# A change to a kernel

A Trainium2 kernel in raw Bass. Each change is traced through the code before it is run; then its result is given, and at the end why.

## The inputs

From the reference program:

~~~python
kernel_name = 'mk_cond_resid_d4_seqx_r8_154bd7'
~~~

The reference program's inputs, by name, type and shape:

~~~text
x: float32 [128, 32, 256]
itok_B_0_7: int32 [128]
itok_B_1_198: int32 [128]
itok_Bx257_0_4111: int32 [128, 257]
itok_B_37_3939: int32 [128]
itok_B_0_6: int32 [128]
L0_cond_weights: float32 [8, 32, 32]
L1_cond_weights: float32 [200, 32, 32]
L2_cond_Wq: float32 [256, 256]
L2_cond_Wk: float32 [128, 256]
L2_cond_Wv: float32 [128, 256]
L2_cond_Wo: float32 [256, 256]
L2_cond_q_norm_scale: float32 [32]
L2_cond_k_norm_scale: float32 [32]
L2_cond_k_blocks: float32 [4112, 4, 16, 32]
L2_cond_v_blocks: float32 [4112, 4, 16, 32]
L3_cond_W: float32 [256, 256]
L3_cond_A: float32 [8, 16, 256]
L3_cond_Bm: float32 [8, 256, 16]
L3_cond_scalings: float32 [8]
~~~

## The kernel

This version passes the check below. Parts that the changes do not touch are left out, as marked.

~~~python
from contextlib import ExitStack
import numpy as np
import concourse.bass as bass
from concourse import mybir
ALU = mybir.AluOpType
ACT = mybir.ActivationFunctionType
F32 = mybir.dt.float32
BF16 = mybir.dt.bfloat16
I32 = mybir.dt.int32
AX_X = mybir.AxisListType.X
P = 128
SEQS = 128
ROWS = 32
FEAT = 256
TILES = 32
PAIRS = TILES // 2
SPT = 4
HEADS, KVH, HD = 8, 4, 32
BLOCK = 16
BLKW = KVH * BLOCK * HD
NBLOCKS = 16 * 257
SLOTS = 257
WINDOW = 128
WB = 11
WS = WB
SPG = 8
GROUPS = SEQS // SPG
GR = SPG * WS
GP = 96
KEYS = WB * BLOCK
MAIN = 128
REST = KEYS - MAIN
DUO = 2 * KEYS + 16
P_AT = (0, KEYS + 16, DUO, DUO + KEYS + 16)
V_AT = (0, 64, 32, 96)
ENT = 3 * SEQS
FIRST_ENT = WINDOW // BLOCK
SKIP = 8192
ADAPTERS, RANK = 8, 16
INTS = 3 + SLOTS + 2 * SEQS + TILES
FLOATS = ADAPTERS + 2 * HD
HALF = TILES // 2
LEAD = PAIRS
SCAT = 4
UNITS = 4
COUPLES = SEQS // 2
CPG = SPG // 2
KV = 2 * KVH * HD
W_PARTS = (1024, 512, 512, 256, 256)
NEG = -1.0e30
EPS = 1e-6
MAGIC = 12582912.0
TWO_PI = 6.283185307179586
# ... lines 54 to 56 left out
class Chain:
    def __init__(self, engine, sem):
        self.engine, self.sem, self.base, self.n = engine, sem, 0, 0
    def mark(self, instruction):
        instruction.then_inc(self.sem, 1)
        self.n += 1
    def wait(self):
        self.engine.wait_ge(self.sem, self.base + self.n)
    def link(self, instruction):
        self.mark(instruction)
        self.wait()
    def start(self, base):
        self.base, self.n = base, 0
def spread(ap, axis, n):
    ap = ap.unsqueeze(axis)
    shape = list(ap.shape)
    shape[axis] = n
    return ap.broadcast_to(shape)
def drop(ap):
    return ap.rearrange("p o n -> p (o n)")
def wait_from(engine, sem, value):
    if isinstance(value, int) and value <= 0:
        return
    engine.wait_ge(sem, value)
def build(nc, x, ints, floats, w0, w1, weights, kv, out):
    with ExitStack() as ctx:
        ctx.enter_context(nc.allow_non_contiguous_dma(reason="index columns and adapter factors"))
        def sb(name, shape, dt=F32):
            return ctx.enter_context(nc.sbuf_tensor(name, shape, dt))
        def sem(name):
            return ctx.enter_context(nc.semaphore(name))
        def dram(name, shape, dt=F32):
            return nc.dram_tensor(name, shape, dt).ap()
        d_mix = dram("mix_scratch", [2, SEQS, ROWS * ROWS])
        d_new = dram("new_scratch", [ENT * BLOCK, 2 * KVH * HD])
        xres = sb("xres", [P, TILES, FEAT])
# ... lines 93 to 101 left out
        wqkvT, woT, w3T, laT = (wts[:, a:a + n].rearrange("p (c n) -> p c n", c=2) for a, n in zip(w_at[:4], W_PARTS))
        lbT = wts[:, w_at[4]:]
# ... lines 104 to 109 left out
        admask = sb("admask", [P, SEQS])
# ... lines 111 to 117 left out
        def tmp(n, dt=F32):
            a = q1[:, used[0]:used[0] + n]
            used[0] += n
            return a if dt == F32 else a.bitcast(dt)
# ... lines 122 to 183 left out
        probT = rp[:, 1536:1536 + 1536].rearrange("p (a n) -> p a n", a=2)
        qs = rp[:, 3456:3456 + 512].rearrange("p (a n) -> p a n", a=2)
        negm = sb("negm", [P, 2, KVH])
        sums = sb("sums", [P, 2, KVH])
        rinv = sb("rinv", [P, 2, KVH])
        e1 = early[:].rearrange("p a b n -> p (a b n)")
        oT = e1[:, 256:512].rearrange("p (u n) -> p u n", u=2)
        x3T = e1[:, 512:768]
        xam = e1[:, 768:896]
        ys = e1[:, 896:1408].rearrange("p (a n) -> p a n", a=2)
        psS = ctx.enter_context(nc.psum_tensor("score_banks", [P, KVH, 512], F32))
        psP = [ctx.enter_context(nc.psum_tensor(f"probT_bank{i}", [P, 512], F32)) for i in range(2)]
        psK = ctx.enter_context(nc.psum_tensor("keys_bank", [P, 512], F32))
        psZ = ctx.enter_context(nc.psum_tensor("out_bank", [P, 512], F32))
        psX1, psX2, psKV = [psS[:, 0], psS[:, 1]], [psS[:, 2], psS[:, 3]], [psP[0], psP[1], psK, psZ]
        psQ, psQT = [psS[:, k] for k in range(4)], [psK, psZ]
        headsT = psP[1][:, 256:384]
        blk_bc, row_ps, win_ps = psZ[:, 0:ENT], psK[:, 0:TILES], psK[0:GR, 64:64 + 2 * GROUPS]
        s = {n: sem(n) for n in (
            "ld_idx", "ld_scales", "ld_w", "ld_x", "ld_x_rest", "consts", "bounds", "mix_gather", "mix_eye", "mix_store", "mix_load0", "mix_load1",
            "mix_zero", "blank_st", "ent_sel", "ent_bc", "row_sel", "row_bc", "row_in", "win_sel", "win_bc", "win_in", "ent_idx", "angles", "trig", "tables",
            "blk_in0", "blk_in1", "blk_st0", "blk_st1", "pool_chain", "dve_chain",
            "l0", "x1", "l1", "x2", "kv", "square", "sumsq", "root", "norm", "vcopy", "krow",
            "q", "qsquare", "qsumsq", "qroot", "qnorm", "roped", "qt", "qte",
# ... lines 208 to 214 left out
        s_out = [s["out0"], s["out1"]]
# ... lines 216 to 219 left out
        X_FIRST = 8
# ... lines 221 to 224 left out
        def mix_in(engine, half, l):
            rows = d_mix[l].rearrange("(t b) (c d) -> b c t d", b=SPT, d=ROWS)
            at = slice(HALF * half, HALF * half + HALF)
            for b in range(SPT):
                engine.dma_start(mixing[32 * b:32 * b + 32, l, at, 32 * b:32 * b + 32], rows[b][:, at, :]
                                 ).then_inc(s_mix_load[half], 16)
        block = ctx.enter_context(nc.Block())
        @block.sync
        def _(sp):
            sp.dma_start(idx, ints).then_inc(s["ld_idx"], 16)
            sp.dma_start(scales[:], floats).then_inc(s["ld_scales"], 16)
            x_rows = x.rearrange("(t b) c f -> (b c) t f", b=SPT)
            sp.dma_start(d_new_blocks[1], kvflat[0:SEQS]).then_inc(s["blank_st"], 16)
            sp.dma_start(xres[:, 0:X_FIRST, :], x_rows[:, 0:X_FIRST, :]).then_inc(s["ld_x"], 16)
            sp.wait_ge(s["mix_eye"], 1)
            sp.dma_start(d_mix.rearrange("l b n -> b l n"), mix_raw).then_inc(s["mix_store"], 16)
            sp.wait_ge(s["mix_zero"], 2)
            sp.wait_ge(s["mix_store"], 16)
            mix_in(sp, 0, 0)
            sp.dma_start(xres[:, X_FIRST:HALF, :], x_rows[:, X_FIRST:HALF, :]).then_inc(s["ld_x_rest"], 16)
            mix_in(sp, 1, 0)
            sp.dma_start(xres[:, HALF:TILES, :], x_rows[:, HALF:TILES, :]).then_inc(s["ld_x_rest"], 16)
            sp.dma_start(wts[:], weights).then_inc(s["ld_w"], 16)
            for k in range(2):
                sp.wait_ge(s_blk_in[k], 16)
                sp.dma_start(d_new_blocks[2 * k], copied[k]).then_inc(s_blk_st[k], 16)
            def store(m, par):
                sp.wait_ge(s["y"], m + 1)
                sp.dma_start(out.rearrange("(t b) c f -> t (b c) f", b=SPT)[bass.ds(m, 1)].rearrange("t p f -> p (t f)"),
                             ys[:, par, :]).then_inc(s_out[par], 16)
            def values_out(grp, par):
                sp.wait_ge(s_raw[par], (grp - par) * 8 + 16)
                sp.wait_ge(s_patched[par], (grp - par) * 8 + 16)
                sp.dma_start(d_val[bass.ds(grp, 1)].rearrange("o (r t) n -> (o r) t n", t=BLOCK),
                             kvbuf[0:GP, par, :].rearrange("p (t k n) -> p k t n", t=BLOCK, k=2)[:, 1]
                             ).then_inc(s_v_out[par], 16)
            def values_in(grp, par, first):
                sp.wait_ge(s_v_out[par], (grp - par) * 8 + 16)
                if not first:
                    sp.wait_ge(s["pv"], grp * CPG - CPG)
                else:
                    sp.wait_ge(s["v_zero"], 1)
                keys = d_val[bass.ds(grp, 1)][:, 0:GR * BLOCK].rearrange("o (b k) n -> k (o b) n", b=SPG)
                sp.dma_start(vnat[:, par, :, 0, :], keys[0:MAIN]).then_inc(s_v_main[par], 16)
                for a in range(2):
                    sp.dma_start(vnat[64 * a:64 * a + REST, par, :, 1, 64 * a:64 * a + 64], keys[MAIN:KEYS, :, 64 * a:64 * a + 64]
                                 ).then_inc(s_v_rest[par], 16)
            def step(grp, par):
                values_out(grp, par)
                if not (isinstance(grp, int) and grp == 2):
                    store(grp * 2 - 5, 1)
                store(grp * 2 - 4, 0)
                values_in(grp, par, False)
            for grp in range(2):
                values_out(grp, grp)
                values_in(grp, grp, True)
            step(2, 0)
            step(3, 1)
            with sp.Fori(2, GROUPS // 2) as two:
                step(two * 2, 0)
                step(two * 2 + 1, 1)
            for m in range(TILES - 5, TILES):
                store(m, m % 2)
            sp.wait_ge(s_out[0], 16 * TILES // 2)
            sp.wait_ge(s_out[1], 16 * TILES // 2)
        @block.gpsimd
        def _(pool):
            ch = Chain(pool, s["pool_chain"])
            g = nc.gpsimd
            kw = dict(allow_small_or_imprecise_dtypes=True)
            g.iota(rel, pattern=[[1, SLOTS]], base=0, channel_multiplier=0, **kw)
# ... lines 296 to 316 left out
            for l, w in ((0, w0), (1, w1)):
                g.indirect_dma_start(mix_raw[:, l, :], None, w.rearrange("n c d -> n (c d)"),
                                     bass.IndirectOffsetOnAxis(ap=mixi[:, l:l + 1], axis=0),
                                     bounds_check=w.shape[0] - 1, oob_is_err=False).then_inc(s["mix_gather"], 16)
            g.memset(winidx[:].rearrange("p k g -> p (k g)"), SKIP).then_inc(s["no_rows"], 1)
            pool.wait_ge(s["mix_gather"], 32)
            g.tensor_scalar(mix_raw[:, :, ::ROWS + 1], mix_raw[:, :, ::ROWS + 1], 1.0, None, ALU.add).then_inc(s["mix_eye"], 1)
            def entry_gather(k):
                g.indirect_dma_start(copied[k], None, kvflat,
                                     bass.IndirectOffsetOnAxis(ap=enti[:, 2 * k:2 * k + 1], axis=0),
                                     bounds_check=NBLOCKS - 1, oob_is_err=False).then_inc(s_blk_in[k], 16)
            def gate():
                ch.wait()
                ch.mark(g.tensor_tensor(gates[0:1, 0:1], gates[0:1, 1:2], gates[0:1, 2:3], ALU.add))
            def scatter(n):
                pool.wait_ge(s["krow"], n // 2 + 1)
                pool.wait_ge(s["vcopy"], n // 2 + 1)
                g.indirect_dma_start(d_new, bass.IndirectOffsetOnAxis(ap=rowidx[:, n:n + 1], axis=0),
                                     newrows[:, n, :], None, bounds_check=ENT * BLOCK - 1, oob_is_err=False
                                     ).then_inc(s_scat[n // (TILES // SCAT)], 16)
            def hidden(c, slot, first):
                if not first:
                    pool.wait_ge(s["negmax"], c * 4 - 12)
                ch.mark(g.tensor_copy(boundc[:, slot, :], bounds[:, :, bass.ds(c, 1)].rearrange("p k o -> p (k o)")))
                gate()
                for at, of, k, op in ((0, slice(0, MAIN), 0, ALU.is_lt), (MAIN, slice(MAIN, KEYS), 1, ALU.is_gt),
                                      (KEYS, slice(0, MAIN), 0, ALU.is_lt)):
                    n = of.stop - of.start
                    g.tensor_scalar(hide[:, slot, at:at + n], kpos[:, of], boundc[:, slot, k:k + 1], NEG, op, ALU.mult
                                    ).then_inc(s["hide"], 1)
            def tile_in(m, par, first):
                if not first:
                    pool.wait_ge(s["scores"], m * 2 - 2)
                g.tensor_copy(qs[:, par, :], qtres[:, bass.ds(m, 1), :].rearrange("p o n -> p (o n)")).then_inc(s["tile_in"], 1)
                for k in range(2):
                    hidden(m * 2 + k, 2 * par + k, first)
            def columns(grp, par):
                ch.link(g.tensor_copy(wincol[:, par, :], winidx[:, :, bass.ds(grp, 1)].rearrange("p k o -> p (k o)")))
                gate()
            def from_cache(grp, par):
                g.indirect_dma_start(kvbuf[0:GP, par, :], None, kvflat,
                                     bass.IndirectOffsetOnAxis(ap=wincol[:, par, 0:1], axis=0),
                                     bounds_check=NBLOCKS - 1, oob_is_err=False).then_inc(s_raw[par], 16)
            def from_patched(grp, par):
                pool.wait_ge(s_raw[par], (grp - par) * 8 + 16)
                gate()
                g.indirect_dma_start(kvbuf[0:GP, par, :], None, d_patched,
                                     bass.IndirectOffsetOnAxis(ap=wincol[:, par, 1:2], axis=0),
                                     bounds_check=ENT - 1, oob_is_err=False).then_inc(s_patched[par], 16)
            def fetch(grp, par):
                pool.wait_ge(s["unit"], grp * UNITS - UNITS)
                pool.wait_ge(s_v_out[par], (grp - par) * 8)
                columns(grp, par)
                from_cache(grp, par)
# ... lines 371 to 374 left out
            pool.wait_ge(s["win_in"], 1)
            pool.wait_ge(s["l1"], PAIRS)
            for grp in range(2):
                columns(grp, grp)
# ... lines 379 to 391 left out
            for grp in range(2):
                from_patched(grp, grp)
            pool.wait_ge(s["roped"], PAIRS)
            pool.wait_ge(s["qte"], PAIRS)
            pool.wait_ge(s["bounds"], 4)
            for m in range(2):
# ... lines 398 to 400 left out
            def part3(grp, par):
                tile_in(grp * 2 - 4, 0, False)
                fetch(grp, par)
                tile_in(grp * 2 - 3, 1, False)
                from_patched(grp, par)
# ... lines 406 to 416 left out
        def _(act):
# ... lines 418 to 427 left out
            def x1_out(i):
                act.wait_ge(s["l0"], i + 1)
                wait_from(act, s["l1"], i - 1)
                a.copy(x1s[:, i % 2, :], psX1[i % 2]).then_inc(s["x1"], 1)
            def x2_out(i):
                act.wait_ge(s["l1"], i + 1)
                a.copy(xres[:, 2 * i:2 * i + 2, :].rearrange("p t f -> p (t f)"), psX2[i % 2]).then_inc(s["x2"], 1)
            def squares(i):
                act.wait_ge(s["kv"], i + 1)
                if i == 0:
                    act.wait_ge(s_blk_st[1], 16)
                wait_from(act, s["sumsq"], i - 1)
                a.activation(sq[:, i % 2, 0:256].rearrange("p (t n) -> p t n", t=2),
                             psKV[i % 4][:, :].rearrange("p (t n) -> p t n", t=2)[:, :, 0:P], ACT.Square).then_inc(s["square"], 1)
            def value_rows(i):
                if i == 0:
                    act.wait_ge(s["win_in"], 1)
                a.copy(newrows[:, 2 * i:2 * i + 2, P:256],
                       psKV[i % 4][:, :].rearrange("p (t n) -> p t n", t=2)[:, :, P:256]).then_inc(s["vcopy"], 1)
            def root(i):
                act.wait_ge(s["sumsq"], i + 1)
                wait_from(act, s["norm"], i - 1)
                a.activation(sd[:, i % 2, 0:8], ss[:, i % 2, 0:8], ACT.Sqrt, bias=epsb[:], scale=1.0 / HD).then_inc(s["root"], 1)
            def q_squares(i):
                act.wait_ge(s["q"], i + 1)
                wait_from(act, s["qsumsq"], i - 1)
                if i == 0:
                    act.wait_ge(s["sumsq"], PAIRS)
                a.activation(sq[:, i % 2, :], psQ[i % 4], ACT.Square).then_inc(s["qsquare"], 1)
            def q_root(i):
                act.wait_ge(s["qsumsq"], i + 1)
                wait_from(act, s["qnorm"], i - 1)
                a.activation(sd[:, i % 2, :], ss[:, i % 2, :], ACT.Sqrt, bias=epsb[:], scale=1.0 / HD).then_inc(s["qroot"], 1)
            def qT_out(i):
                act.wait_ge(s["qt"], i + 1)
                act.wait_ge(s_scat[2 * i // (TILES // SCAT)], 16 * TILES // SCAT)
                a.copy(qtres[:, 2 * i:2 * i + 2, :].rearrange("p o (b u t) -> p u (o b) t", u=2, b=SPT),
                       psQT[i % 2][:, :].rearrange("p (u b t) -> p u b t", u=2, t=ROWS)).then_inc(s["qte"], 1)
            x1_out(0)
            for i in range(1, LEAD):
# ... lines 468 to 486 left out
            def unit_out(grp, par, u):
                act.wait_ge(s["unit"], grp * UNITS + (u + 1))
                if not (isinstance(grp, int) and grp < 2):
                    act.wait_ge(s["scores"], grp * CPG - CPG)
                a.copy(kT[:, par, :, 4 * u:4 * u + 4], psK[:, 0:4 * GR].rearrange("p (o r) -> p r o", o=4)).then_inc(s["unite"], 1)
            def exps(c, par, half):
                for h in (2 * half, 2 * half + 1):
                    act.wait_ge(s["negmax"], c * 4 + (h + 1))
                    ins = a.activation(prob[:, par, P_AT[h]:P_AT[h] + KEYS], prob[:, par, P_AT[h]:P_AT[h] + KEYS], ACT.Exp,
                                       bias=negm[:, par, h:h + 1], scale=-1.0, accum_out=sums[:, par, h:h + 1])
                ins.then_inc(s["expd"], 1)
            def probT_out(c, par):
                act.wait_ge(s["pt0"], c + 1)
                if not (isinstance(c, int) and c < 2):
                    act.wait_ge(s["pv"], c - 1)
                a.copy(probT[:, par, 0:512], psP[0][:, :]).then_inc(s["pte0"], 1)
            def heads_out(c, par, m):
                act.wait_ge(s["pv"], c + 1)
                if par == 0:
                    wait_from(act, s["wo"], m)
                a.copy(oT[:, :, 64 * par:64 * par + 64].rearrange("p u (s t) -> p u s t", s=2),
                       headsT.rearrange("p (s u t) -> p u s t", s=2, u=2)).then_inc(s["ote"], 1)
            def y_out(m, par):
                act.wait_ge(s["l3"], m + 1)
                if not (isinstance(m, int) and m < 2):
                    act.wait_ge(s_out[par], (m - par) * 8)
                a.copy(ys[:, par, :], psZ[:, 0:256]).then_inc(s["y"], 1)
            def period(o, k):
                known = isinstance(o, int)
                c, m, par = o * 8 + k, o * 4 + k // 2, k % 2
                first, last = known and c == 0, known and c == COUPLES - 1
                group = o * 2 + k // CPG + 1
                units = k % CPG < 2 and not (known and group >= GROUPS)
                if par == 0 and not (known and m < 2):
                    y_out(m - 2, (k // 2) % 2)
                if not first:
                    heads_out(c - 1, 1 - par, m)
                if not last:
                    exps(c + 1, 1 - par, 0)
                if units:
                    unit_out(group, (k // CPG + 1) % 2, 2 * (k % CPG))
                if not last:
                    exps(c + 1, 1 - par, 1)
                probT_out(c, par)
                if units:
                    unit_out(group, (k // CPG + 1) % 2, 2 * (k % CPG) + 1)
# ... lines 533 to 539 left out
                period(0, k)
            with act.Fori(1, COUPLES // 8 - 1) as o:
                for k in range(8):
                    period(o, k)
            for k in range(8):
                period(COUPLES // 8 - 1, k)
            y_out(TILES - 2, 0)
            heads_out(COUPLES - 1, 1, TILES - 1)
            y_out(TILES - 1, 1)
        @block.vector
        def _(dve):
            v = nc.vector
            ch = Chain(dve, s["dve_chain"])
            link = ch.link
            v.memset(kvbuf[:, 0, :], 0.0).then_inc(s["mix_zero"], 1)
# ... lines 555 to 581 left out
            v.tensor_tensor(ent_sel.rearrange("p (b e) -> p b e", e=3), spread(ident[:], 2, 3),
                            spread(blkw[:, FIRST_ENT:FIRST_ENT + 3], 1, SEQS), ALU.mult).then_inc(s["ent_sel"], 1)
            link(v.tensor_scalar(pos[:], pos[:], pf[:, 1:2], None, ALU.add))
            link(v.tensor_tensor(ang, spread(pos[:], 2, 16), spread(invf[:], 1, TILES), ALU.mult))
# ... lines 586 to 612 left out
            T = lambda k: tok[:, k, :]
# ... lines 614 to 644 left out
            def rope_table(t):
                for w, src in ((0, cosb), (1, sinb)):
                    ins = v.tensor_tensor(
                        rope[:, :, 2 * t + w, :].rearrange("p t (u d) -> p t u d", u=2),
                        spread(src, 2, 2),
                        spread(nscale[:, t, w, :].rearrange("p (u d) -> p u d", u=2), 1, TILES), ALU.mult)
                ins.then_inc(s["tables"], 1)
# ... lines 652 to 656 left out
            def sumsq(i):
                dve.wait_ge(s["square"], i + 1)
                wait_from(dve, s["root"], i - 1)
                v.tensor_reduce(ss[:, i % 2, 0:8], sq[:, i % 2, 0:256].rearrange("p (h d) -> p h d", d=HD), axis=AX_X,
                                op=ALU.add).then_inc(s["sumsq"], 1)
# ... lines 662 to 682 left out
            def q_sumsq(i):
                dve.wait_ge(s["qsquare"], i + 1)
                wait_from(dve, s["qroot"], i - 1)
                v.tensor_reduce(ss[:, i % 2, :], sq[:, i % 2, :].rearrange("p (h d) -> p h d", d=HD), axis=AX_X,
                                op=ALU.add).then_inc(s["qsumsq"], 1)
# ... lines 688 to 709 left out
            for b in range(2):
                at = slice(64 * b, 64 * b + 64)
                rem_of = rem_bc[at].rearrange("p (c s) -> p s c", s=2)[:, b]
                ch.mark(v.tensor_scalar(bounds[at, 0], rem_of, pf[at, 1:2], 1.0, ALU.add, ALU.add))
                v.tensor_scalar(bounds[at, 1], rem_of, pf[at, 1:2], float(WINDOW), ALU.add, ALU.add).then_inc(s["bounds"], 1)
            ch.wait()
            for b in range(2):
# ... lines 717 to 720 left out
            def others(lo_, hi_):
                for i in range(lo_, hi_):
                    ch.mark(v.scalar_tensor_tensor(out=eq3[:, i, :], in0=blk_bc, scalar=blkw[:, i:i + 1], in1=e_plus,
                                                   op0=ALU.is_equal, op1=ALU.mult))
                ch.wait()
                link(v.tensor_reduce(entf[:, lo_:hi_], eq3[:, lo_:hi_, :], axis=AX_X, op=ALU.max))
# ... lines 727 to 736 left out
            for k in range(2):
                v.tensor_tensor(win_sel[:, k, :].rearrange("p (b i) -> p b i", b=SPG), spread(win_f[:, k, :], 1, SPG),
                                spread(within[:], 2, WS), ALU.mult).then_inc(s["win_sel"], 1)
            dve.wait_ge(s["win_bc"], 1)
            dve.wait_ge(s["no_rows"], 1)
# ... lines 742 to 759 left out
            def maxes(c, par, half, slot):
                if half == 0:
                    dve.wait_ge(s["scores"], c + 1)
                    dve.wait_ge(s["hide"], c * 3 + 3)
                    if not (isinstance(c, int) and c < 2):
                        dve.wait_ge(s["pt1"], c - 1)
                    v.memset(ready[:], 0.0)
                for h in (2 * half, 2 * half + 1):
                    at = MAIN if h % 2 else 0
                    v.tensor_tensor_reduce(out=prob[:, par, P_AT[h]:P_AT[h] + KEYS], in0=psS[:, h, 0:KEYS],
                                           in1=hide[:, slot, at:at + KEYS], scale=-1.0, scalar=-NEG, op0=ALU.add, op1=ALU.min,
                                           accum_out=negm[:, par, h:h + 1]).then_inc(s["negmax"], 1)
            def normalise(c, par, half):
                dve.wait_ge(s["expd"], c * 2 + (half + 1))
                v.reciprocal(rinv[:, par, 2 * half:2 * half + 2], sums[:, par, 2 * half:2 * half + 2]).then_inc(s["rinv"], 1)
                dve.wait_ge(s["rinv"], c * 2 + (half + 1))
                for h in (2 * half, 2 * half + 1):
                    at = slice(P_AT[h], P_AT[h] + KEYS)
                    ins = v.tensor_scalar(prob[:, par, at], prob[:, par, at], rinv[:, par, h:h + 1], None, ALU.mult)
                ins.then_inc(s["normed"], 1)
            def probT_out(c, par):
                dve.wait_ge(s["pt1"], c + 1)
                if not (isinstance(c, int) and c < 2):
                    dve.wait_ge(s["pv"], c - 1)
                v.tensor_copy(probT[:, par, 512:768], psP[1][:, 0:256]).then_inc(s["pte1"], 1)
            def add3(m):
                dve.wait_ge(s["wo"], m + 1)
                v.tensor_tensor(x3T, xres[:, bass.ds(m, 1), :].rearrange("p o f -> p (o f)"), psZ[:, 0:256],
                                ALU.add).then_inc(s["x3"], 1)
            def adapt_in(m):
                dve.wait_ge(s["xa"], m + 1)
                v.tensor_tensor(xam.rearrange("p (b t) -> p b t", b=SPT),
                                psZ[:, 256:256 + P].rearrange("p (b t) -> p b t", b=SPT),
                                spread(admask[:, bass.ds(m * SPT, SPT)], 2, ROWS),
                                ALU.mult).then_inc(s["xam"], 1)
            def period(o, k):
                known = isinstance(o, int)
                c, m, par = o * 8 + k, o * 4 + k // 2, k % 2
                first, last = known and c == 0, known and c == COUPLES - 1
                if not last:
                    for half in range(2):
                        maxes(c + 1, 1 - par, half, (k + 1) % 4)
                if par == 1 and not (known and m < 1):
                    adapt_in(m - 1)
                probT_out(c, par)
                if not last:
                    normalise(c + 1, 1 - par, 0)
                if par == 0 and not (known and m < 1):
                    add3(m - 1)
                if not last:
                    normalise(c + 1, 1 - par, 1)
            dve.wait_ge(s["qte"], PAIRS)
            dve.wait_ge(s["x2"], PAIRS)
            v.memset(prob.rearrange("p a (j n) -> p a j n", j=2)[:, :, :, KEYS:KEYS + 16], 0.0)
            for half in range(2):
                maxes(0, 0, half, 0)
            for half in range(2):
                normalise(0, 0, half)
            for k in range(8):
                period(0, k)
            with dve.Fori(1, COUPLES // 8 - 1) as o:
                for k in range(8):
                    period(o, k)
            for k in range(8):
                period(COUPLES // 8 - 1, k)
            add3(TILES - 1)
            adapt_in(TILES - 1)
        @block.tensor
        def _(pe):
            t_ = nc.tensor
            pe.wait_ge(s["consts"], 1)
            def mix0(i):
                wait_from(pe, s["x1"], i - 1)
                if i == HALF // 2:
                    pe.wait_ge(s_mix_load[1], 128)
                if i == X_FIRST // 2:
                    pe.wait_ge(s["ld_x_rest"], 32)
                for n in (2 * i, 2 * i + 1):
                    ins = t_.matmul(psX1[i % 2][:, 256 * (n % 2):256 * (n % 2) + 256],
                                    mixing[:, 0, n, :], xres[:, n, :], start=True, stop=True)
                ins.then_inc(s["l0"], 1)
            def mix1(i):
                pe.wait_ge(s["x1"], i + 1)
                wait_from(pe, s["x2"], i - 1)
                for n in (2 * i, 2 * i + 1):
                    for c in range(2):
                        at = 256 * (n % 2) + P * c
                        ins = t_.matmul(psX2[i % 2][:, at:at + P], x1s[:, i % 2, at:at + P],
                                        mixing[:, 1, n, :], start=True, stop=True)
                ins.then_inc(s["l1"], 1)
            def project_kv(i):
                pe.wait_ge(s["x2"], i + 1)
                wait_from(pe, s["norm"], i - 3)
                wait_from(pe, s["vcopy"], i - 3)
                for n in (2 * i, 2 * i + 1):
                    for c in range(2):
                        ins = t_.matmul(psKV[i % 4][:, 256 * (n % 2):256 * (n % 2) + 256], xres[:, n, P * c:P * c + P],
                                        wqkvT[:, c, 256:512], start=(c == 0), stop=(c == 1))
                ins.then_inc(s["kv"], 1)
            def project_q(i):
                wait_from(pe, s["qnorm"], i - 3)
                for n in (2 * i, 2 * i + 1):
                    for c in range(2):
                        ins = t_.matmul(psQ[i % 4][:, 256 * (n % 2):256 * (n % 2) + 256], xres[:, n, P * c:P * c + P],
                                        wqkvT[:, c, 0:256], start=(c == 0), stop=(c == 1))
                ins.then_inc(s["q"], 1)
            def qT(i):
                pe.wait_ge(s["roped"], i + 1)
                wait_from(pe, s["qte"], i - 1)
                if i == 0:
                    pe.wait_ge(s["norm"], PAIRS)
                    pe.wait_ge(s["vcopy"], PAIRS)
                for n in range(2):
                    for u in range(2):
                        ins = t_.transpose(psQT[i % 2][:, 256 * u + P * n:256 * u + P * n + P],
                                           stage[:, i % 2, 256 * n + P * u:256 * n + P * u + P], ident[:])
                ins.then_inc(s["qt"], 1)
            pe.wait_ge(s["ent_sel"], 1)
            t_.matmul(blk_bc, ones[:], ent_sel, start=True, stop=True).then_inc(s["ent_bc"], 1)
            def row_indices():
                pe.wait_ge(s["row_sel"], 1)
                for b in range(SPT):
                    ins = t_.matmul(row_ps[32 * b:32 * b + 32, :], rows_f[:], ident[:, b::SPT], start=True, stop=True,
                                    skip_group_check=True)
                ins.then_inc(s["row_bc"], 1)
            def window_indices():
                pe.wait_ge(s["win_sel"], 2)
                for k in range(2):
                    ins = t_.matmul(win_ps[:, GROUPS * k:GROUPS * k + GROUPS], win_sel[:, k, :], group_of[:], start=True,
                                    stop=True, skip_group_check=True)
                ins.then_inc(s["win_bc"], 1)
# ... lines 891 to 899 left out
            for i in range(PAIRS):
# ... lines 901 to 907 left out
                project_kv(i)
            pe.wait_ge(s["x2"], PAIRS)
            for i in range(2):
                project_q(i)
            for i in range(PAIRS + 2):
                if i + 2 < PAIRS:
                    project_q(i + 2)
                if i > 1:
                    qT(i - 2)
            pe.wait_ge(s["qte"], PAIRS)
            pe.wait_ge(s["w3_plus_one"], 1)
            def unit(grp, par, u):
                wait_from(pe, s["unite"], grp * UNITS + u)
                if u == 0:
                    pe.wait_ge(s_raw[par], (grp - par) * 8 + 16)
                    pe.wait_ge(s_patched[par], (grp - par) * 8 + 16)
                for o in range(4):
                    ins = t_.transpose(psK[:, o * GR:(o + 1) * GR],
                                       kvbuf[0:GR, par, KV * (4 * u + o):KV * (4 * u + o) + P], ident[0:GR, 0:GR])
                ins.then_inc(s["unit"], 1)
            def scores(c, k, grp, m):
                wait_from(pe, s["negmax"], c * 4)
                if k % 2 == 0:
                    pe.wait_ge(s["tile_in"], m + 1)
                if k % CPG == 0:
                    pe.wait_ge(s["unite"], grp * UNITS + UNITS)
                par, tile = (k // CPG) % 2, (k // 2) % 2
                def score(b, g_, n, w, blocks):
                    r = WS * (2 * (k % CPG) + b) + w
                    return t_.matmul(psS[64 * b:64 * b + 64, g_, n:n + BLOCK * blocks],
                                     qs[HD * g_:HD * g_ + HD, tile, P * (k % 2) + 64 * b:P * (k % 2) + 64 * b + 64],
                                     kT[HD * g_:HD * g_ + HD, par, r:r + blocks, :].rearrange("p r t -> p (r t)"),
                                     start=True, stop=True, skip_group_check=True)
                for g_ in (0, 2):
                    for b in range(2):
                        score(b, g_, 0, 0, WB)
                for g_ in (1, 3):
                    for b in range(2):
                        score(b, g_, 0, MAIN // BLOCK, REST // BLOCK)
                for g_ in (1, 3):
                    for b in range(2):
                        ins = score(b, g_, REST, 0, MAIN // BLOCK)
                ins.then_inc(s["scores"], 1)
            def probs_T(c, par):
                pe.wait_ge(s["normed"], c * 2 + 2)
                wait_from(pe, s["pte0"], c)
                for g_ in range(KVH):
                    ins = t_.transpose(psP[0][:, P * g_:P * g_ + P], prob[:, par, P_AT[g_] + (g_ % 2) * REST:P_AT[g_] + (g_ % 2) * REST + MAIN], ident[:])
                ins.then_inc(s["pt0"], 1)
                wait_from(pe, s["pte1"], c)
                wait_from(pe, s["ote"], c)
                for a in range(2):
                    ins = t_.transpose(psP[1][:, P * a:P * a + P], prob[:, par, DUO * a + MAIN:DUO * a + 2 * MAIN], ident[:])
                ins.then_inc(s["pt1"], 1)
            def values(c, k, grp):
                pe.wait_ge(s["pte0"], c + 1)
                pe.wait_ge(s["pte1"], c + 1)
                if k % CPG == 0:
                    pe.wait_ge(s_v_main[(k // CPG) % 2], (grp - (k // CPG) % 2) * 8 + 16)
                    pe.wait_ge(s_v_rest[(k // CPG) % 2], (grp - (k // CPG) % 2) * 16 + 32)
                wait_from(pe, s["ote"], c)
                for b in range(2):
                    for h in range(2):
                        for g_ in range(KVH):
                            at = (4 + g_ // 2 if h else g_) * P + 64 * b
                            ins = t_.matmul(headsT[HD * g_:HD * g_ + HD, 64 * b:64 * b + 64],
                                            vnat[:, (k // CPG) % 2, 2 * (k % CPG) + b, h, V_AT[g_]:V_AT[g_] + HD],
                                            probT[:, k % 2, at:at + 64],
                                            start=(h == 0), stop=(h == 1), skip_group_check=True)
                ins.then_inc(s["pv"], 1)
            def project(m):
                pe.wait_ge(s["ote"], m * 2 + 2)
                wait_from(pe, s["y"], m)
                for f in range(2):
                    for u in range(2):
                        ins = t_.matmul(psZ[:, P * f:P * f + P], woT[:, u, P * f:P * f + P], oT[:, u, :],
                                        start=(u == 0), stop=(u == 1))
                ins.then_inc(s["wo"], 1)
            def adapter(m):
                pe.wait_ge(s["x3"], m + 1)
                for f in range(2):
                    ins = t_.matmul(psZ[:, 256:256 + P], laT[:, f, :], x3T[:, P * f:P * f + P], start=(f == 0), stop=(f == 1))
                ins.then_inc(s["xa"], 1)
            def final(m):
                pe.wait_ge(s["xam"], m + 1)
                for f in range(2):
                    t_.matmul(psZ[:, 0:256], x3T[:, P * f:P * f + P], w3T[:, f, :], start=(f == 0), stop=False)
                t_.matmul(psZ[:, 0:256], xam, lbT, start=False, stop=True).then_inc(s["l3"], 1)
            def period(o, k):
                known = isinstance(o, int)
                c, m, par = o * 8 + k, o * 4 + k // 2, k % 2
                first, last = known and c == 0, known and c == COUPLES - 1
                group = o * 2 + k // CPG + 1
                units = k % CPG < 2 and not (known and group >= GROUPS)
                if not last:
                    scores(c + 1, (k + 1) % 8, o * 2 + (k + 1) // CPG, o * 4 + (k + 1) // 2)
                if not first:
                    values(c - 1, (k - 1) % 8, o * 2 + (k - 1) // CPG)
                if units:
                    unit(group, (k // CPG + 1) % 2, 2 * (k % CPG))
                if par == 1 and not (known and m < 1):
                    adapter(m - 1)
                probs_T(c, par)
                if units:
                    unit(group, (k // CPG + 1) % 2, 2 * (k % CPG) + 1)
                if not (known and m < 1):
                    if par == 0:
                        project(m - 1)
                    else:
                        final(m - 1)
            for u in range(UNITS):
                unit(0, 0, u)
            scores(0, 0, 0, 0)
            for k in range(8):
                period(0, k)
            with pe.Fori(1, COUPLES // 8 - 1) as o:
                for k in range(8):
                    period(o, k)
            for k in range(8):
                period(COUPLES // 8 - 1, k)
            values(COUPLES - 1, 7, GROUPS - 1)
            project(TILES - 1)
            adapter(TILES - 1)
            final(TILES - 1)
def kernel(**inputs):
    import numpy as _np
    import concourse.bacc as _bacc
    from concourse import mybir as _mybir
    from concourse.bass_utils import run_bass_kernel_spmd as _run
    i = {k: _np.asarray(v) for k, v in inputs.items()}
    t = lambda k: i["L2_cond_" + k]
    def halves(w):
        return w.reshape(w.shape[0], 2, P).transpose(2, 1, 0).reshape(P, -1)
    wq = t("Wq").reshape(KVH, 2, HD, FEAT).transpose(1, 0, 2, 3).reshape(2 * P, FEAT)
    order = [0, 2, 1, 3]
    wv = t("Wv").reshape(KVH, HD, FEAT)[order].reshape(P, FEAT)
    wqkv = _np.concatenate([wq, t("Wk"), wv], axis=0)
    wo = t("Wo").reshape(FEAT, KVH, 2, HD).transpose(1, 3, 2, 0).reshape(P, -1)
    la = i["L3_cond_A"].reshape(P, FEAT)
    lb = i["L3_cond_Bm"].transpose(0, 2, 1).reshape(P, FEAT)
    weights = _np.concatenate([halves(wqkv), wo, halves(i["L3_cond_W"]), halves(la), lb], axis=1)
    heads = {"k_blocks": [0, 1, 2, 3], "v_blocks": order}
    kv = _np.concatenate([t(k)[:, heads[k]].transpose(0, 2, 1, 3).reshape(NBLOCKS, BLOCK, KVH * HD) for k in heads], axis=2)
    lens = i["itok_B_37_3939"]
    every = lambda v: _np.broadcast_to(v[None, :], (P, v.shape[0]))
    ints = _np.concatenate([i["itok_B_0_7"][:, None], i["itok_B_1_198"][:, None], lens[:, None], i["itok_Bx257_0_4111"],
                            every(lens), every(i["itok_B_0_6"]),
                            _np.repeat(lens.reshape(TILES, SPT).T, ROWS, axis=0)], axis=1)
    floats = _np.concatenate([every(i["L3_cond_scalings"]), every(t("q_norm_scale")), every(t("k_norm_scale"))], axis=1)
    given = {"x": i["x"], "ints": ints, "floats": floats, "w0": i["L0_cond_weights"], "w1": i["L1_cond_weights"],
             "weights": weights, "kv": kv}
    nc = _bacc.Bacc("TRN2", target_bir_lowering=False, num_devices=1)
    arrays, args = {}, []
    for name, a in given.items():
        a = _np.ascontiguousarray(a)
        arrays[f"in_{name}"] = a
        args.append(nc.dram_tensor(f"in_{name}", a.shape, _mybir.dt.from_np(a.dtype), kind="ExternalInput").ap())
    out = nc.dram_tensor("out", (SEQS, ROWS, FEAT), _mybir.dt.float32, kind="ExternalOutput").ap()
    build(nc, *args, out)
    r = _run(nc, [arrays], core_ids=[0])
    return r.results[0]["out"]
~~~

## The check

Each version is built for the chip and then run in the instruction-level simulator with its race detector on. The run must end, and the outputs must be finite and agree with the reference within bounds. A version can fail by a data race, a semaphore race, a deadlock, NaN or inf, wrong values, a read of memory that it has not written, or a refusal by the build. The simulator fills memory that was never written with NaN and refuses most reads of bytes that still belong to an earlier tile. The race detector takes semaphore waits and drains, with what follows from them, as order. Queue order serves between TensorE's matmuls and transposes, except in the row-tile case below; on another engine it does not order a compute instruction's write after an earlier compute instruction's read, whatever the distance. It also counts as data races, when nothing orders them, two engines on one PSUM bank and 32-partition quadrant, reads included; two matmuls from different row tiles of one tiling mode into one bank and quadrant; and two Pool instructions in which different Q7 cores both read or both write the same 16 partitions, the cores being counted from each operand's start partition. A wait on an engine's compute instruction covers its earlier compute instructions. Most reads of SBUF or PSUM bytes last written under another tensor's name are refused, padding included.

## Change 1, to the kernel above

~~~diff
--- before.py
+++ after.py
@@ -187,10 +187,10 @@
         sums = sb("sums", [P, 2, KVH])
         rinv = sb("rinv", [P, 2, KVH])
         e1 = early[:].rearrange("p a b n -> p (a b n)")
-        oT = e1[:, 256:512].rearrange("p (u n) -> p u n", u=2)
-        x3T = e1[:, 512:768]
-        xam = e1[:, 768:896]
-        ys = e1[:, 896:1408].rearrange("p (a n) -> p a n", a=2)
+        oT = e1[:, 0:512].rearrange("p (u n) -> p u n", u=2)
+        x3T = e1[:, 512:1024].rearrange("p (f n) -> p f n", f=2)
+        xam = e1[:, 1024:1280]
+        ys = e1[:, 1280:1792].rearrange("p (a n) -> p a n", a=2)
         psS = ctx.enter_context(nc.psum_tensor("score_banks", [P, KVH, 512], F32))
         psP = [ctx.enter_context(nc.psum_tensor(f"probT_bank{i}", [P, 512], F32)) for i in range(2)]
         psK = ctx.enter_context(nc.psum_tensor("keys_bank", [P, 512], F32))
@@ -198,6 +198,7 @@
         psX1, psX2, psKV = [psS[:, 0], psS[:, 1]], [psS[:, 2], psS[:, 3]], [psP[0], psP[1], psK, psZ]
         psQ, psQT = [psS[:, k] for k in range(4)], [psK, psZ]
         headsT = psP[1][:, 256:384]
+        psX3, psXA = psS[:, 0:2, 256:512], psS[:, 2, 256:512]
         blk_bc, row_ps, win_ps = psZ[:, 0:ENT], psK[:, 0:TILES], psK[0:GR, 64:64 + 2 * GROUPS]
         s = {n: sem(n) for n in (
             "ld_idx", "ld_scales", "ld_w", "ld_x", "ld_x_rest", "consts", "bounds", "mix_gather", "mix_eye", "mix_store", "mix_load0", "mix_load1",
@@ -270,19 +271,23 @@
                     sp.dma_start(vnat[64 * a:64 * a + REST, par, :, 1, 64 * a:64 * a + 64], keys[MAIN:KEYS, :, 64 * a:64 * a + 64]
                                  ).then_inc(s_v_rest[par], 16)
             def step(grp, par):
-                values_out(grp, par)
                 if not (isinstance(grp, int) and grp == 2):
                     store(grp * 2 - 5, 1)
+                values_in(grp, par, False)
+                if not (isinstance(grp, int) and grp == GROUPS - 1):
+                    values_out(grp + 1, 1 - par)
                 store(grp * 2 - 4, 0)
-                values_in(grp, par, False)
             for grp in range(2):
                 values_out(grp, grp)
                 values_in(grp, grp, True)
+            values_out(2, 0)
             step(2, 0)
             step(3, 1)
-            with sp.Fori(2, GROUPS // 2) as two:
+            with sp.Fori(2, GROUPS // 2 - 1) as two:
                 step(two * 2, 0)
                 step(two * 2 + 1, 1)
+            step(GROUPS - 2, 0)
+            step(GROUPS - 1, 1)
             for m in range(TILES - 5, TILES):
                 store(m, m % 2)
             sp.wait_ge(s_out[0], 16 * TILES // 2)
@@ -500,27 +505,30 @@
                 if not (isinstance(c, int) and c < 2):
                     act.wait_ge(s["pv"], c - 1)
                 a.copy(probT[:, par, 0:512], psP[0][:, :]).then_inc(s["pte0"], 1)
-            def heads_out(c, par, m):
+            def heads_out(c, kk, pair):
                 act.wait_ge(s["pv"], c + 1)
-                if par == 0:
-                    wait_from(act, s["wo"], m)
-                a.copy(oT[:, :, 64 * par:64 * par + 64].rearrange("p u (s t) -> p u s t", s=2),
+                if kk == 0:
+                    wait_from(act, s["wo"], pair)
+                a.copy(oT[:, :, 64 * kk:64 * kk + 64].rearrange("p u (s t) -> p u s t", s=2),
                        headsT.rearrange("p (s u t) -> p u s t", s=2, u=2)).then_inc(s["ote"], 1)
             def y_out(m, par):
                 act.wait_ge(s["l3"], m + 1)
                 if not (isinstance(m, int) and m < 2):
                     act.wait_ge(s_out[par], (m - par) * 8)
-                a.copy(ys[:, par, :], psZ[:, 0:256]).then_inc(s["y"], 1)
+                a.copy(ys[:, par, :], psZ[:, 256 * par:256 * par + 256]).then_inc(s["y"], 1)
             def period(o, k):
                 known = isinstance(o, int)
                 c, m, par = o * 8 + k, o * 4 + k // 2, k % 2
                 first, last = known and c == 0, known and c == COUPLES - 1
                 group = o * 2 + k // CPG + 1
                 units = k % CPG < 2 and not (known and group >= GROUPS)
-                if par == 0 and not (known and m < 2):
-                    y_out(m - 2, (k // 2) % 2)
+                pair, kk = o * 2 + k // 4, k % 4
+                if kk == 0 and not (known and pair < 2):
+                    y_out(pair * 2 - 3, 1)
+                if kk == 3 and not (known and pair < 1):
+                    y_out(pair * 2 - 2, 0)
                 if not first:
-                    heads_out(c - 1, 1 - par, m)
+                    heads_out(c - 1, (k - 1) % 4, o * 2 + (k - 1) // 4)
                 if not last:
                     exps(c + 1, 1 - par, 0)
                 if units:
@@ -543,8 +551,9 @@
                     period(o, k)
             for k in range(8):
                 period(COUPLES // 8 - 1, k)
+            y_out(TILES - 3, 1)
+            heads_out(COUPLES - 1, 3, PAIRS - 1)
             y_out(TILES - 2, 0)
-            heads_out(COUPLES - 1, 1, TILES - 1)
             y_out(TILES - 1, 1)
         @block.vector
         def _(dve):
@@ -782,16 +791,16 @@
                 if not (isinstance(c, int) and c < 2):
                     dve.wait_ge(s["pv"], c - 1)
                 v.tensor_copy(probT[:, par, 512:768], psP[1][:, 0:256]).then_inc(s["pte1"], 1)
-            def add3(m):
-                dve.wait_ge(s["wo"], m + 1)
-                v.tensor_tensor(x3T, xres[:, bass.ds(m, 1), :].rearrange("p o f -> p (o f)"), psZ[:, 0:256],
-                                ALU.add).then_inc(s["x3"], 1)
-            def adapt_in(m):
-                dve.wait_ge(s["xa"], m + 1)
-                v.tensor_tensor(xam.rearrange("p (b t) -> p b t", b=SPT),
-                                psZ[:, 256:256 + P].rearrange("p (b t) -> p b t", b=SPT),
-                                spread(admask[:, bass.ds(m * SPT, SPT)], 2, ROWS),
-                                ALU.mult).then_inc(s["xam"], 1)
+            def add3(pair):
+                dve.wait_ge(s["wo"], pair + 1)
+                wait_from(dve, s["l3"], pair * 2)
+                v.tensor_tensor(x3T.rearrange("p f (n t) -> p f n t", n=2),
+                                xres[:, bass.ds(pair * 2, 2), :].rearrange("p n (f t) -> p f n t", f=2),
+                                psX3.rearrange("p f (n t) -> p f n t", n=2), ALU.add).then_inc(s["x3"], 1)
+            def adapt_in(pair):
+                dve.wait_ge(s["xa"], pair + 1)
+                v.tensor_tensor(xam.rearrange("p (b t) -> p b t", t=ROWS), psXA.rearrange("p (b t) -> p b t", t=ROWS),
+                                spread(admask[:, bass.ds(pair * 2 * SPT, 2 * SPT)], 2, ROWS), ALU.mult).then_inc(s["xam"], 1)
             def period(o, k):
                 known = isinstance(o, int)
                 c, m, par = o * 8 + k, o * 4 + k // 2, k % 2
@@ -799,15 +808,15 @@
                 if not last:
                     for half in range(2):
                         maxes(c + 1, 1 - par, half, (k + 1) % 4)
-                if par == 1 and not (known and m < 1):
-                    adapt_in(m - 1)
+                pair, kk = o * 2 + k // 4, k % 4
+                if kk == 1 and not (known and pair < 1):
+                    adapt_in(pair - 1)
                 probT_out(c, par)
                 if not last:
                     normalise(c + 1, 1 - par, 0)
-                if par == 0 and not (known and m < 1):
-                    add3(m - 1)
-                if not last:
                     normalise(c + 1, 1 - par, 1)
+                if kk == 0 and not (known and pair < 1):
+                    add3(pair - 1)
             dve.wait_ge(s["qte"], PAIRS)
             dve.wait_ge(s["x2"], PAIRS)
             v.memset(prob.rearrange("p a (j n) -> p a j n", j=2)[:, :, :, KEYS:KEYS + 16], 0.0)
@@ -822,8 +831,8 @@
                     period(o, k)
             for k in range(8):
                 period(COUPLES // 8 - 1, k)
-            add3(TILES - 1)
-            adapt_in(TILES - 1)
+            add3(PAIRS - 1)
+            adapt_in(PAIRS - 1)
         @block.tensor
         def _(pe):
             t_ = nc.tensor
@@ -975,24 +984,29 @@
                                             probT[:, k % 2, at:at + 64],
                                             start=(h == 0), stop=(h == 1), skip_group_check=True)
                 ins.then_inc(s["pv"], 1)
-            def project(m):
-                pe.wait_ge(s["ote"], m * 2 + 2)
-                wait_from(pe, s["y"], m)
+            def project(pair):
+                pe.wait_ge(s["ote"], pair * 4 + 4)
+                wait_from(pe, s["x3"], pair)
                 for f in range(2):
                     for u in range(2):
-                        ins = t_.matmul(psZ[:, P * f:P * f + P], woT[:, u, P * f:P * f + P], oT[:, u, :],
-                                        start=(u == 0), stop=(u == 1))
+                        ins = t_.matmul(psX3[:, f, :], woT[:, u, P * f:P * f + P], oT[:, u, :],
+                                        start=(u == 0), stop=(u == 1), skip_group_check=True)
                 ins.then_inc(s["wo"], 1)
-            def adapter(m):
-                pe.wait_ge(s["x3"], m + 1)
+            def adapter(pair):
+                pe.wait_ge(s["x3"], pair + 1)
+                wait_from(pe, s["xam"], pair)
                 for f in range(2):
-                    ins = t_.matmul(psZ[:, 256:256 + P], laT[:, f, :], x3T[:, P * f:P * f + P], start=(f == 0), stop=(f == 1))
+                    ins = t_.matmul(psXA, laT[:, f, :], x3T[:, f, :], start=(f == 0), stop=(f == 1), skip_group_check=True)
                 ins.then_inc(s["xa"], 1)
-            def final(m):
-                pe.wait_ge(s["xam"], m + 1)
+            def final(pair, j):
+                pe.wait_ge(s["xam"], pair + 1)
+                wait_from(pe, s["y"], pair * 2 + (j - 1))
+                at = slice(P * j, P * j + P)
                 for f in range(2):
-                    t_.matmul(psZ[:, 0:256], x3T[:, P * f:P * f + P], w3T[:, f, :], start=(f == 0), stop=False)
-                t_.matmul(psZ[:, 0:256], xam, lbT, start=False, stop=True).then_inc(s["l3"], 1)
+                    t_.matmul(psZ[:, 256 * j:256 * j + 256], x3T[:, f, at], w3T[:, f, :], start=(f == 0), stop=False,
+                              skip_group_check=True)
+                t_.matmul(psZ[:, 256 * j:256 * j + 256], xam[:, at], lbT, start=False, stop=True, skip_group_check=True
+                          ).then_inc(s["l3"], 1)
             def period(o, k):
                 known = isinstance(o, int)
                 c, m, par = o * 8 + k, o * 4 + k // 2, k % 2
@@ -1005,16 +1019,17 @@
                     values(c - 1, (k - 1) % 8, o * 2 + (k - 1) // CPG)
                 if units:
                     unit(group, (k // CPG + 1) % 2, 2 * (k % CPG))
-                if par == 1 and not (known and m < 1):
-                    adapter(m - 1)
+                pair, kk = o * 2 + k // 4, k % 4
+                dense = not (known and pair < 1)
+                if kk == 1 and dense:
+                    adapter(pair - 1)
                 probs_T(c, par)
                 if units:
                     unit(group, (k // CPG + 1) % 2, 2 * (k % CPG) + 1)
-                if not (known and m < 1):
-                    if par == 0:
-                        project(m - 1)
-                    else:
-                        final(m - 1)
+                if kk == 0 and dense:
+                    project(pair - 1)
+                if kk > 1 and dense:
+                    final(pair - 1, kk - 2)
             for u in range(UNITS):
                 unit(0, 0, u)
             scores(0, 0, 0, 0)
@@ -1026,9 +1041,10 @@
             for k in range(8):
                 period(COUPLES // 8 - 1, k)
             values(COUPLES - 1, 7, GROUPS - 1)
-            project(TILES - 1)
-            adapter(TILES - 1)
-            final(TILES - 1)
+            project(PAIRS - 1)
+            adapter(PAIRS - 1)
+            for j in range(2):
+                final(PAIRS - 1, j)
 def kernel(**inputs):
     import numpy as _np
     import concourse.bacc as _bacc
~~~

### Trace

1. Diff inventory.
- Views of `early`: `oT` widens to `e1[:, 0:512]`, `x3T` to 512:1024, `xam` to 1024:1280, `ys` to 1280:1792.
- `psX3 = psS[:, 0:2, 256:512]` (score banks 0 and 1) and `psXA = psS[:, 2, 256:512]` (score bank 2) are new PSUM views.
- Sync queue: `values_in` moves ahead of the stores, `values_out` runs one group ahead, and the last two steps are peeled.
- ACT: `heads_out` fills four 64-column parts per pair of tiles; `y_out` reads one half of `psZ`, chosen by `par`, at kk 0 and kk 3.
- DVE: `add3` and `adapt_in` run once per pair, reading `psX3` and `psXA`.
- PE: `project`, `adapter` and `final` work per pair; `wo`, `x3`, `xa`, `xam` now count pairs, while `l3` and `y` still count tiles.

2. Shapes. `project` has moving operand `oT[:, u, :]`, 256 columns, and output `psX3[:, f, :]`, 256 fp32 in one bank. `final` has a stationary `x3T[:, f, at]` of 128 columns and 256 outputs. `add3` views 2 x (2 x 128) on all three operands. `xam` is 8 x 32 = 256, and `admask` gives `2 * SPT` = 8 columns. These agree. The definition of `early` is among the omitted lines, so its extent of at least 1792 is left open.

3. Does `scores` overwrite `psX3` data? Scores use columns 0:176, and the dense results 256:512. A `start=True` clears written-bits over the bank, not data, per the Trainium skill's PSUM page. Each `project` group (u = 0, 1) is contiguous on the PE queue, so no foreign start falls inside it. Values survive.

4. Counts. `project(0)` in period c = 4 waits `ote` >= 4, which is `heads_out` 0..3; `heads_out(3)` is in ACT period 4. `heads_out(4)`, in period 5, has kk = 0, pair = 1 and waits `wo` >= 1, from `project(0)`. `add3(p)` waits `l3` >= 2p, so both `final(p-1, j)` have read `x3T`. `adapter(p)` waits `x3` >= p+1 and `xam` >= p. At the end `project(15)` waits `ote` >= 64. All can be met.

5. Sync queue. For group g, `values_in(g)` waits `pv` >= 4g-4, after `store(2g-5)`, whose `y_out(2g-5)` is in ACT period 4g-4. `values(4g)` first needs the data in PE period 4g+1. `values_out(g+1)` needs `s_patched` of g+1, which Pool issues after `scores` >= 4g-4 and `unit` >= 4g; units of group g-1 end in period 4g-7. `store(2g-4)` follows with `y_out` in period 4g-1. Then `y_out(2g-3)` in period 4g needs `store(2g-5)`, already issued. The loop runs `two` = 2..6, groups 4..13; 14 and 15 follow, and 15 skips its `values_out`. No cycle appears.

6. Is the write of `psX3` ordered after the DVE read of the same banks? In PE period 4, `scores(5)` is issued, then `values(3)`, `unit`, `probs_T(4)`, a second `unit`, `project(0)`. DVE reads banks 0..3 in `maxes(5)`. The second unit, u = 1, waits `unite` >= 2*4+1 = 9; that `unit_out` follows `exps(5, 1, 0)` on ACT, which waits `negmax` >= 22, heads 0 and 1 of couple 5. Banks 0 and 1 have therefore been read. This middle case is closed by `wait_from(pe, s["unite"], grp * UNITS + u)`.

7. The same at c = 60: o = 7, k = 4, group = 16, so `units` is false by `group >= GROUPS`. `project(14)` then waits `ote` >= 60 and `x3` >= 14; `probs_T(60)` waits `normed` >= 122, from DVE period 59. None implies `maxes(61)`. There the read of banks 0 and 1 and the matmul write are unordered.

8. Now the reader of `psX3`. In DVE period 4 the order is `maxes(5)`, `probT_out(4)`, `normalise(5)` twice, `add3(0)`. `add3(0)` reads banks 0 and 1 once `wo` >= 1. What holds PE's next scores off it? After `project(0)` PE enters period 5 with `scores(6)`: `wait_from(pe, s["negmax"], c * 4)` asks for 24, which is reached by `maxes(5)`, before `add3(0)` on DVE. With k = 6, `k % 2 == 0` adds `tile_in` >= 4. Pool's `tile_in(3)` waits `scores` >= 4, and the preceding `hidden` calls wait on `negmax`, not on `x3`. The `unite` wait applies only at `k % CPG == 0`, not k = 6. No wait on `x3` or any later DVE count stands before `scores(6)`.

9. So `scores(6)`, writing psS banks 0..3 on partitions 0..127, is unordered against `add3(0)` reading banks 0 and 1 on the same quadrants. Columns differ, but the Trainium skill's PSUM page says that different addresses in one bank and quadrant still collide, a read against a matmul write included. PE reaches `scores(6)` right after `project(0)`, just when `wo` releases `add3(0)`. The adapter's later `x3` wait comes after `scores(6)` is issued.

10. Bank 2 likewise. `adapter(0)` in PE period 5 follows `scores(6)` and `unit` u = 2, which waits only for `unite` >= 10, an ACT copy of period 4. DVE's `maxes(6)` reads bank 2 in period 5, and `x3` >= 1 belongs to period 4. Write and read are unordered. Afterwards `adapt_in(0)` reads bank 2 following `maxes(6)`, while `scores(7)` needs only `negmax` >= 28, given by `maxes(6)`. A second unordered pair.

11. `psZ`: `final(0, 1)` waits `wait_from(pe, s["y"], pair * 2 + (j - 1))` = 0, hence nothing, while ACT's `y_out(0)` waits `l3` >= 1 and reads the other half of the same bank. In period 7, `probs_T(7)` waits `ote` >= 7, but `heads_out(6)` comes after `y_out(0)` on ACT, so ACT order through `ote` closes this pair. `final(1, 0)` in period 10 is closed in the same way against `y_out(1)` of period 8. At the tail, though, `final(15, 1)` waits `y` >= 30, covering only `y_out` 0..29, and `y_out(30)` follows the last `heads_out(63)`; that pair is open.

12. Weighing: counts, shapes and the sync order hold, and no wrong value follows from the columns. The dense results were put into score banks whose only guard, `negmax`, precedes `add3` and `adapt_in`. The earliest fault is `add3(0)` against `scores(6)`, missing its order on every schedule, with bank 2, couple 60 and the `psZ` tail behind it. The forecast is a data race reported as a PSUM bank conflict.

Verdict before the run: it fails with a data race (chance of passing: 3 in 100).

### Result

The version failed with a data race.

~~~text
PsumBankConflict: PSUM bank conflict (core 0): DVE READ(score_banks) and the earlier PE WRITE(score_banks) both use PSUM bank 0, partitions 0-31, and nothing orders them: the earlier instruction is PE instruction #506 and engine DVE is only synchronized with PE instructions through #505.
Prior Instruction I-3831 :  PE Matmult wait:S[tile_in]>=4 out=[dt.float32@score_banks_set:[[2048, 64], [1, 176]]] in=[dt.float32@window_set+2112:[[8192, 32], [1, 176]], dt.float32@rope_set+3712:[[4096, 32], [1, 64]]] start_tensor_calc=True stop_tensor_calc=True tile_size=(32, 64) tile_position=(0, 0) 
Current Instruction I-2573 : DVE TensorTensor wait:S[wo]>=1 out=[dt.float32@early_set+512:[[4096, 128], [1, 512]]] in=[dt.float32@xres_set:[[8192, 128], [128, 2], [256, 2], [1, 128]], dt.float32@score_banks_set+256:[[2048, 128], [512, 2], [1, 256]]] op=AluOpType.add  update:S[x3]++1
~~~

## Trying a fix

Steps 8 and 9 found it: PE #506, waiting `tile_in` >= 4, is the first score of `scores(6)`; the DVE TensorTensor waiting `wo` >= 1 is `add3(0)`, synchronized only through #505. Steps 7, 10 and 11 name the same slip at banks 0 to 2 and `psZ`, mended too.

~~~diff
--- before.py
+++ after.py
@@ -1001,5 +1001,5 @@
             def final(pair, j):
                 pe.wait_ge(s["xam"], pair + 1)
-                wait_from(pe, s["y"], pair * 2 + (j - 1))
+                wait_from(pe, s["y"], pair * 2 + j)
                 at = slice(P * j, P * j + P)
                 for f in range(2):
@@ -1014,4 +1014,10 @@
                 group = o * 2 + k // CPG + 1
                 units = k % CPG < 2 and not (known and group >= GROUPS)
+                pair, kk = o * 2 + k // 4, k % 4
+                dense = not (known and pair < 1)
+                if kk == 1 and dense:
+                    pe.wait_ge(s["x3"], pair)
+                if kk == 2 and dense:
+                    pe.wait_ge(s["xam"], pair)
                 if not last:
                     scores(c + 1, (k + 1) % 8, o * 2 + (k + 1) // CPG, o * 4 + (k + 1) // 2)
@@ -1020,7 +1026,6 @@
                 if units:
                     unit(group, (k // CPG + 1) % 2, 2 * (k % CPG))
-                pair, kk = o * 2 + k // 4, k % 4
-                dense = not (known and pair < 1)
                 if kk == 1 and dense:
+                    pe.wait_ge(s["negmax"], c * 4 + 7)
                     adapter(pair - 1)
                 probs_T(c, par)
@@ -1028,4 +1033,5 @@
                     unit(group, (k // CPG + 1) % 2, 2 * (k % CPG) + 1)
                 if kk == 0 and dense:
+                    pe.wait_ge(s["negmax"], c * 4 + 6)
                     project(pair - 1)
                 if kk > 1 and dense:
~~~

Scores now wait for `add3` and `adapt_in`; `project` and `adapter` wait for the maxima's reads of banks 0, 1 and 2; `final` waits for the preceding `y_out`. Each awaited DVE or ACT instruction depends only on PE work queued earlier, so no cycle appears; the largest `negmax` count, 251 at c = 61, stays below 256. The remaining risk is the wider `early` views, whose other users are left out, and loop iterations that the first run never reached. Chance of passing: 83 in 100.

The patched version passed the check.

The patched version passed, so the added waits close the reported pair and bring no deadlock; it was not run on a chip. The patch cures the fault and keeps the dense work in pairs. It gives up overlap: the `x3` and `xam` waits hold all four banks' scores, bank 3's included, until `add3` or `adapt_in` has read. No run tested the `negmax` and `y` hunks alone.

## Why change 1 failed

The rule is the check's: two engines on one PSUM bank and quadrant need an order, disjoint columns or not. In the passing kernel the dense products stayed in `psZ`, so `maxes` was the only DVE reader of the score banks in the loop, and the `negmax` wait was enough.

A chip is exposed too: the Trainium skill's PSUM page reports error 1004 and wrong data when a TensorE write and a VectorE read overlap there, disjoint columns included.

The trace in hindsight. One detail of step 1 is false: `values_in` moves ahead of `store(grp * 2 - 4, 0)` only, while `store(grp * 2 - 5, 1)` still precedes it, as step 5 has it. Steps 8 and 9 decided the case and hold.

The failing run stopped at the first pair, so the findings of step 7, step 10 and the tail in step 11 were never reported by a run. By the code each is open, and the patched version orders each.

The extent of `early`, left open in step 2 for an omitted line, stopped neither the failing run before its conflict nor the patched version, which ran to the end. Step 8 leans on Pool code that is partly omitted, though the message confirms that no order exists.

To carry over. When results move into unused columns of PSUM banks that another pipeline cycles through, check that every two accesses by different engines to one bank and quadrant, reads included, are ordered, directly or through other waits: here that pipeline's writes against the new reader as well as the old one, and the new writes against the old reader.
